# A change to a kernel

A Trainium2 kernel in Tile for eight cores. Each change is traced through the code before it is run; then its result is given, and at the end why.

## The inputs

From the reference program:

~~~python
kernel_name = 'mk_macaron_d1_jaxref_r4_5dcc6d'
~~~

The reference program's inputs, by name, type and shape, before any split over the cores:

~~~text
L0_attn_x: bfloat16 [2, 2048, 256]
L0_attn_Wq: bfloat16 [256, 256]
L0_attn_bq: bfloat16 [256]
L0_attn_Wk: bfloat16 [256, 256]
L0_attn_bk: bfloat16 [256]
L0_attn_Wv: bfloat16 [256, 256]
L0_attn_bv: bfloat16 [256]
L0_attn_Wo: bfloat16 [256, 256]
L0_attn_bo: bfloat16 [256]
L0_ffn_router_w: bfloat16 [4, 256]
L0_ffn_rn_g: bfloat16 [256]
L0_ffn_rn_b: bfloat16 [256]
L0_ffn_w1: bfloat16 [4, 256, 512]
L0_ffn_ln_g: bfloat16 [4, 512]
L0_ffn_ln_b: bfloat16 [4, 512]
L0_ffn_w2: bfloat16 [4, 512, 256]
L0_ffn_on_g: bfloat16 [256]
L0_ffn_on_b: bfloat16 [256]
~~~

## The kernel

This version passes the check below.

~~~python
import numpy as np
import ml_dtypes
from contextlib import ExitStack
import concourse.bass as bass
import concourse.tile as tile
from concourse import mybir
from concourse.libnrt import TRN2_NUM_CORES_PER_NODE, PhysicalAddress, get_dma_mask_from_physical, logical_to_physical_core_id
BF = mybir.dt.bfloat16
F32 = mybir.dt.float32
AF = mybir.ActivationFunctionType
ALU = mybir.AluOpType
AX = mybir.AxisListType
P = 128
D = 256
E = 4
HF = 512
NT = 4
EPS = 1e-5
def input_shard_spec():
    return {"L0_attn_x": ("core_a", ("core_b", "hbm"), None)}
N_ENG = 8
def _route(logical, node):
    phys = logical_to_physical_core_id(logical, node, trn_type="TRN2")
    rank = logical % 8
    root = logical_to_physical_core_id(logical - rank, node, trn_type="TRN2")
    legal = get_dma_mask_from_physical(phys, root)
    eng = [e for e in range(16) if legal >> e & 1][:N_ENG]
    assert len(eng) == N_ENG, (len(eng), phys, root)
    pa = PhysicalAddress.from_phys(root)
    return phys, (rank, pa.rid, pa.pnc, sum(1 << e for e in eng))
def _routes():
    tables = [dict(_route(lg, node) for lg in range(TRN2_NUM_CORES_PER_NODE)) for node in range(2)]
    same = tables[0] == tables[1]
    n = TRN2_NUM_CORES_PER_NODE * (1 if same else 2)
    def pick(arm):
        return tables[0 if same else arm.node_id_4 & 1][arm.pa.phys]
    return n, pick
def _consts():
    ident = np.eye(P)
    causal = (np.arange(P)[:, None] <= np.arange(P)[None, :]).astype(np.float64)
    blk = (np.arange(P)[:, None] // 16 == np.arange(P)[None, :] // 16).astype(np.float64)
    e0 = np.zeros((P, P))
    e0[0, :] = 1.0
    rt = (np.arange(P)[:, None] % 16 == np.arange(16)[None, :]).astype(np.float64)
    c = np.concatenate([ident, causal, blk, e0, rt], axis=1)
    return c.astype(ml_dtypes.bfloat16)
def _prefix_tables():
    out = np.zeros((8, P, P))
    for me in range(8):
        for r in range(8):
            if r // 4 == me // 4 and r < me:
                for n in range(16):
                    out[me, r * 16 + n, n::16] = 1.0
    return out.astype(ml_dtypes.bfloat16)
def kernel(tc, ins, outs):
    nc = tc.nc
    out = outs[0]
    x_d = ins["L0_attn_x"]
    consts_d = nc.inline_tensor(_consts(), name="consts")
    pref_d = nc.inline_tensor(_prefix_tables(), name="prefix")
    nc.scalar.preload_act_table_set("natural_log_exp_and_others")
    with ExitStack() as ctx:
        cp = ctx.enter_context(tc.tile_pool(name="cp", bufs=1))
        wk = ctx.enter_context(tc.tile_pool(name="wk", bufs=2))
        ps = ctx.enter_context(tc.tile_pool(name="ps", bufs=1, space=bass.MemoryType.PSUM))
        def bank(tag):
            return ps.tile([P, 512], F32, tag=tag, name=tag, bufs={"m": 4, "o": 2, "y": 2}[tag])
        def tbank(tag):
            return bank(tag)[:].bitcast(BF)
        pinned = [False]
        def mm(*args, **kw):
            i = nc.tensor.matmul(*args, **kw)
            if pinned[0]:
                tc.keep_in_program_order(i)
        def tr(*args, **kw):
            i = nc.tensor.transpose(*args, **kw)
            if pinned[0]:
                tc.keep_in_program_order(i)
        xb = cp.tile([P, NT, D], BF, name="xb")
        nc.sync.dma_start(out=xb[:], in_=x_d[0].rearrange("(t p) d -> p t d", p=P))
        cst = cp.tile([P, 4 * P + 16], BF, name="cst")
        nc.scalar.dma_start(out=cst[:], in_=consts_d[:, :])
        ident, causal, blk, e0 = (cst[:, i * P:(i + 1) * P] for i in range(4))
        rt = cst[:, 512:528]
        prm = cp.tile([16, P], BF, name="prm")
        nc.scalar.dma_start(out=prm[0:8], in_=ins["L0_ffn_router_w"].rearrange("e (k p) -> (e k) p", p=P))
        bt = cp.tile([P, HF], BF, name="bt")
        nc.scalar.dma_start(out=bt[:].rearrange("(e q) h -> e q h", q=32)[:, 0], in_=ins["L0_ffn_ln_b"][:, :])
        w1 = cp.tile([P, E, 2, HF], BF, name="w1")
        gb = cp.tile([P, E, HF], BF, name="gb")
        for e in range(E):
            nc.sync.dma_start(out=w1[:, e], in_=ins["L0_ffn_w1"][e].rearrange("(k p) h -> p k h", p=P))
            nc.sync.dma_start(out=gb[:, e], in_=ins["L0_ffn_ln_g"][e].partition_broadcast(P))
        nc.gpsimd.dma_start(out=prm[8:10], in_=ins["L0_ffn_rn_g"].rearrange("(k p) -> k p", p=P))
        nc.gpsimd.dma_start(out=prm[10:12], in_=ins["L0_ffn_rn_b"].rearrange("(k p) -> k p", p=P))
        nc.gpsimd.dma_start(out=prm[12:14], in_=ins["L0_attn_bq"].rearrange("(k p) -> k p", p=P))
        nc.gpsimd.dma_start(out=prm[14:16], in_=ins["L0_attn_bk"].rearrange("(k p) -> k p", p=P))
        w2 = cp.tile([P, E, 4, D], BF, name="w2")
        nc.sync.dma_start(out=w2[:].rearrange("p e c d -> p (e c) d"), in_=ins["L0_ffn_w2"].rearrange("e (c p) d -> p (e c) d", p=P))
        ong = cp.tile([P, D], BF, name="ong")
        onb = cp.tile([P, D], BF, name="onb")
        bob = cp.tile([P, D], BF, name="bob")
        nc.sync.dma_start(out=ong[:], in_=ins["L0_ffn_on_g"][:].partition_broadcast(P))
        nc.sync.dma_start(out=onb[:], in_=ins["L0_ffn_on_b"][:].partition_broadcast(P))
        nc.sync.dma_start(out=bob[:], in_=ins["L0_attn_bo"][:].partition_broadcast(P))
        wat = cp.tile([P, 4, 2, D], BF, name="wat")
        for i, n in enumerate(("Wk", "Wv", "Wq", "Wo")):
            nc.sync.dma_start(out=wat[:, i], in_=ins["L0_attn_" + n].rearrange("(o p) d -> p o d", p=P))
        kvb = cp.tile([P, 512], BF, name="kvb")
        nc.sync.dma_start(out=kvb[:, 0:256], in_=ins["L0_attn_bk"][:].partition_broadcast(P))
        nc.sync.dma_start(out=kvb[:, 256:512], in_=ins["L0_attn_bv"][:].partition_broadcast(P))
        pid = nc.sync.partition_id()
        rw = cp.tile([P, P], BF, name="rw")
        nc.sync.dma_start(out=rw[:], in_=pref_d[bass.ds(pid, 1), :, :].rearrange("o p f -> (o p) f"))
        zero = cp.tile([P, 512], BF, name="zero")
        nc.vector.memset(zero[:], 0.0)
        eps_t = cp.tile([P, 1], F32, name="eps_t")
        nc.vector.memset(eps_t[:], EPS)
        ones = cp.tile([P, 1], BF, name="ones")
        nc.vector.memset(ones[:], 1.0)
        rneg = cp.tile([P, E, P], BF, name="rneg")
        amat = cp.tile([P, E, P], BF, name="amat")
        nc.vector.memset(rneg[:], 0.0)
        for e in range(E):
            nc.vector.memset(rneg[32 * e:32 * e + 1, e], -1.0)
        stdt = cp.tile([P, 4, 2, P], BF, name="stdt")
        nc.vector.memset(stdt[:].rearrange("p a j q -> p (a j q)"), 0.0)
        onef = cp.tile([P, P], F32, name="onef")
        nc.vector.memset(onef[:], 1.0 / D)
        thr = cp.tile([P, 4, 4], F32, name="thr")
        nc.gpsimd.memset(thr[:], 0.0)
        for i in range(1, 4):
            nc.gpsimd.memset(thr[:, i, 0:i], 1e-37)
        def rsqrt(dst, src, scale=1.0):
            n = src.shape[-1]
            ln = wk.tile([P, n], F32, tag="ln%d" % n, name="ln", bufs=3)
            nc.scalar.activation(out=ln[:], in_=src, func=AF.Ln, bias=eps_t[:], scale=scale)
            nc.scalar.activation(out=dst, in_=ln[:], func=AF.Exp, scale=-0.5)
        def ln_a(src, hf):
            ts = [2 * hf, 2 * hf + 1]
            st = wk.tile([P, 2, 6], F32, tag="st", name="st")
            mv = wk.tile([P, 2, 2], F32, tag="mv", name="mv")
            r1 = wk.tile([P, 2], F32, tag="r1", name="r1")
            for j, t in enumerate(ts):
                nc.vector.bn_stats(out=st[:, j], in_=src[:, t])
                nc.vector.bn_aggr(out=mv[:, j], in_=st[:, j])
            rsqrt(r1[:], mv[:, :, 1])
            h = wk.tile([P, 2, D], BF, tag="h", name="h")
            for j, t in enumerate(ts):
                nc.vector.tensor_scalar(out=h[:, j], in0=src[:, t], scalar1=mv[:, j, 0:1], scalar2=r1[:, j:j + 1], op0=ALU.subtract, op1=ALU.mult)
            return h, mv, r1
        def ln_b(h, n=0):
            hT = wk.tile([P, 2, 256], BF, tag="hT", name="hT")
            tb = bank("m")
            warm(tb, n)
            tp = tb[:].bitcast(BF)
            for j in range(2):
                for k in range(2):
                    tr(tp[:, k * 256 + j * P:k * 256 + (j + 1) * P], h[:, j, k * P:(k + 1) * P], ident)
            nc.scalar.copy(out=hT[:].rearrange("p a b -> p (a b)"), in_=tp[:, 0:512])
            return hT
        def ln_ratio(mv, r1):
            u = wk.tile([P, 2], F32, tag="u", name="u")
            ratio = wk.tile([P, 2], F32, tag="ratio", name="ratio")
            nc.vector.tensor_tensor(out=u[:], in0=mv[:, :, 1], in1=r1[:], op=ALU.mult)
            nc.vector.tensor_tensor(out=u[:], in0=u[:], in1=r1[:], op=ALU.mult)
            rsqrt(ratio[:], u[:])
            return ratio
        def gather(cc, i, ts, x3, allx, outv):
            sl = slice(ts[0], ts[-1] + 1)
            n_arms, arms = _routes()
            for arm in tc.SwitchCoreId([mybir.EngineType.Pool, mybir.EngineType.SP], n=n_arms):
                rank, rid, pnc, mask = arms(arm)
                if rank == 0:
                    cc.wait_entry_barrier(synchronizes=[allx[:, :, sl]])
                    nc.sync.dma_start(out=outv[:, 0, sl], in_=x3[:, sl])
                    cc.wait_inc(cc.sems[i], 7 * N_ENG, acquire=[allx[:, 1:8, sl]])
                    for t in ts:
                        nc.sync.dma_start(out=outv[:, 1:8, t], in_=allx[:, 1:8, t])
                else:
                    cc.remote_dma(allx[:, rank, sl], x3[:, sl], remote_sem=cc.sems[i], pid=pnc, routing_id=rid, dma_engine_mask=mask)
        def warm(b, n):
            for i in range(n):
                mm(b[:], lhsT=zero[:, 0:P], rhs=zero[:], start=True, stop=True)
        for i in range(7):
            warm(bank("m"), 1)
        wc = cp.tile([P, E, 2, HF], BF, name="wc")
        w1g = cp.tile([P, E, 2, HF], BF, name="w1g")
        mneg = cp.tile([P, E, 2], F32, name="mneg")
        def prep_w(e):
            for k in range(2):
                wp = bank("m")
                if k == 0:
                    mm(wp[:], lhsT=amat[:, e], rhs=w1[:, e, 0], start=True, stop=True)
                else:
                    mm(wp[:], lhsT=rneg[:, e], rhs=w1[:, e, 0], start=True, stop=False)
                    mm(wp[:], lhsT=ident, rhs=w1[:, e, 1], start=False, stop=True)
                uc = wk.tile([P, HF], BF, tag="uc", name="uc", bufs=4)
                nc.scalar.activation(out=uc[:], in_=wp[:], func=AF.Copy, scale=-1.0 / HF, accum_out=mneg[:, e, k:k + 1])
                if e == 0:
                    nc.vector.scalar_tensor_tensor(out=w1g[:, e, k], in0=wp[:], scalar=mneg[:, e, k:k + 1], in1=gb[:, e], op0=ALU.add, op1=ALU.mult)
                nc.gpsimd.tensor_scalar(out=wc[:, e, k], in0=uc[:], scalar1=-float(HF), scalar2=mneg[:, e, k:k + 1], op0=ALU.mult, op1=ALU.add)
                if e:
                    nc.vector.tensor_tensor(out=w1g[:, e, k], in0=wc[:, e, k], in1=gb[:, e], op=ALU.mult)
            row = slice(32 * e, 32 * e + 1)
            nc.gpsimd.tensor_copy(out=w1g[row, e, 0], in_=bt[row])
        def spread(hT, eng):
            hx = wk.tile([P, E, 256], BF, tag="hx", name="hx")
            eng.tensor_copy(out=hx[:], in_=hT[:, 0:1].to_broadcast([P, E, 256]))
            return hx
        xT = cp.tile([P, 2, 512], BF, name="xT")
        xtp = tbank("m")
        for t in range(NT):
            for k in range(2):
                tr(xtp[:, k * 512 + t * P:k * 512 + (t + 1) * P], xb[:, t, k * P:(k + 1) * P], ident)
        h0 = ln_a(xb, 0)
        nc.scalar.copy(out=xT[:].rearrange("p a b -> p (a b)"), in_=xtp[:, 0:1024])
        hT0 = ln_b(h0[0])
        nc.vector.tensor_tensor(out=amat[:], in0=rneg[:], in1=ident.unsqueeze(1).to_broadcast([P, E, P]), op=ALU.add)
        prep_w(0)
        par = cp.tile([P, 2], F32, name="par")
        h1 = ln_a(xb, 1)
        hT1 = ln_b(h1[0])
        hx0 = spread(hT0, nc.vector)
        nc.vector.tensor_reduce(out=par[:], in_=blk.rearrange("p (g j f) -> p j g f", j=2, f=16), axis=AX.XY, op=ALU.max)
        prf = cp.tile([P, 16], F32, name="prf")
        prb = cp.tile([P, 12], BF, name="prb")
        wrf = prf[:, 0:8].rearrange("p (e k) -> p k e", k=2)
        wrb = prb[:, 0:8].rearrange("p (e k) -> p k e", k=2)
        rnb = prb[:, 10:12]
        bqkf = prf[:, 12:16].rearrange("p (a k) -> p a k", k=2)
        wg = cp.tile([P, 2, E], F32, name="wg")
        cb = cp.tile([P, 8], F32, name="cb")
        wgc = cp.tile([P, 2, E], F32, name="wgc")
        whl = cp.tile([P, 2, 2, E], BF, name="whl")
        bkp = cp.tile([P, 2], F32, name="bkp")
        ong5 = cp.tile([P, D], F32, name="ong5")
        onb5 = cp.tile([P, D], F32, name="onb5")
        def params(i):
            if i == 0:
                prt = tbank("m")
                tr(prt[:, 0:16], prm[:], ident[0:16, 0:16])
                nc.vector.tensor_copy(out=prf[:], in_=prt[:, 0:16])
                nc.vector.tensor_copy(out=prb[:], in_=prf[:, 0:12])
                for k in range(2):
                    nc.vector.tensor_scalar(out=wg[:, k], in0=wrf[:, k], scalar1=prf[:, 8 + k:9 + k], scalar2=None, op0=ALU.mult)
                nc.vector.tensor_scalar(out=bkp[:], in0=bqkf[:, 1], scalar1=par[:, 1:2], scalar2=None, op0=ALU.mult)
            if i == 1:
                cb_ps = bank("m")
                for k in range(2):
                    mm(cb_ps[:, 0:4], lhsT=rnb[:, k:k + 1].to_broadcast([P, P]), rhs=wrb[:, k], start=(k == 0), stop=(k == 1))
                for k in range(2):
                    mm(cb_ps[:, 4:8], lhsT=onef[:], rhs=wg[:, k], start=(k == 0), stop=(k == 1))
                nc.vector.tensor_copy(out=cb[:], in_=cb_ps[:, 0:8])
                nc.vector.tensor_tensor(out=wgc[:], in0=wg[:], in1=cb[:, 4:8].unsqueeze(1).to_broadcast([P, 2, E]), op=ALU.subtract)
                nc.vector.tensor_copy(out=whl[:, 0], in_=wgc[:])
                nc.vector.tensor_tensor(out=whl[:, 1], in0=wgc[:], in1=whl[:, 0], op=ALU.subtract)
        ln1 = [(hT0, hx0, lambda: ln_ratio(h0[1], h0[2]), h0[2]), (hT1, None, lambda: ln_ratio(h1[1], h1[2]), h1[2])]
        params(0)
        prep_w(1)
        params(1)
        x0b = cp.tile([P, NT, D], F32, name="x0b")
        def base1():
            nc.gpsimd.tensor_scalar(out=ong5[:], in0=ong[:], scalar1=0.5, scalar2=0.0, op0=ALU.mult, op1=ALU.add)
            nc.gpsimd.tensor_scalar(out=onb5[:], in0=onb[:], scalar1=0.5, scalar2=0.0, op0=ALU.mult, op1=ALU.add)
            for t in range(NT):
                nc.gpsimd.tensor_tensor(out=x0b[:, t], in0=xb[:, t], in1=onb5[:], op=ALU.add)
        def ffn(get_ln, src_b5, done, first, flush=None, hooks=[]):
            hx, aas, gts, lns, accs, grs, vps = {}, {}, {}, {}, {}, {}, {}
            hss, obs = [], {}
            def var(hf, e, js, tag="m"):
                if hf not in vps:
                    vps[hf] = wk.tile([P, 2, E, 2], F32, tag="var", name="var")
                raw = first and hf == 0
                for j in js:
                    vp = bank(tag)
                    on_act = j == 1 and (e < 2 or not raw)
                    wv = w1 if raw and not on_act else wc
                    for k in range(2):
                        mm(vp[:], lhsT=lns[hf][0][:, k, j * P:(j + 1) * P], rhs=wv[:, e, k], start=(k == 0), stop=(k == 1))
                    if on_act:
                        sq = wk.tile([P, HF], BF, tag="sq", name="sq")
                        nc.scalar.activation(out=sq[:], in_=vp[:], func=AF.Square, scale=HF ** -0.5, accum_out=vps[hf][:, j, e, 1:2])
                    else:
                        sv = wk.tile([P, 6], F32, tag="sv", name="sv", bufs=4)
                        nc.vector.bn_stats(out=sv[:], in_=vp[:])
                        nc.vector.bn_aggr(out=vps[hf][:, j, e], in_=sv[:])
            def std_a(hf):
                ph = hf if first else 2 + hf
                ln = wk.tile([P, 8], F32, tag="lns", name="lns")
                nc.scalar.activation(out=ln[:], in_=vps[hf][:, :, :, 1].rearrange("p j e -> p (j e)"), func=AF.Ln, bias=eps_t[:], scale=1.0)
                if hf == 0:
                    nc.scalar.activation(out=stdt[:, ph].rearrange("p j (e q) -> p j e q", q=32)[:, :, :, 0], in_=ln[:].rearrange("p (j e) -> p j e", j=2), func=AF.Exp, scale=0.5)
                gr = wk.tile([P, 2, E], F32, tag="gr", name="gr")
                nc.scalar.activation(out=gr[:].rearrange("p j e -> p (j e)"), in_=ln[:], func=AF.Exp, scale=-0.5)
                grs[hf] = gr
            def std_b(hf):
                ph = hf if first else 2 + hf
                sb = bank("m")
                if ph == 2:
                    warm(sb, 3)
                sp = sb[:].bitcast(BF)
                for j in range(2):
                    tr(sp[:, j * P:(j + 1) * P], stdt[:, ph, j], ident)
                for e in range(E):
                    row = slice(32 * e, 32 * e + 1)
                    dst = hss[0][row, e, 0] if hf else hx[0][row, e]
                    if e % 2:
                        nc.vector.tensor_copy(out=dst, in_=sp[row, 0:256])
                    else:
                        nc.scalar.copy(out=dst, in_=sp[row, 0:256])
            def prescale():
                hT = lns[1][0]
                sc = wk.tile([P, 2, E], BF, tag="sc", name="sc")
                nc.vector.tensor_tensor(out=sc[:], in0=grs[1][:], in1=gts[1][:], op=ALU.mult)
                hs = wk.tile([P, E, 2, 256], BF, tag="hs", name="hs")
                hss.append(hs)
                for p in range(2):
                    sp = bank("m")
                    for i in range(2):
                        for j in range(2):
                            mm(sp[:, (i * 2 + j) * P:(i * 2 + j + 1) * P], lhsT=sc[:, j, 2 * p + i:2 * p + i + 1].to_broadcast([P, P]), rhs=ident, start=True, stop=True)
                    sx = wk.tile([P, 2, 256], BF, tag="sx", name="sx")
                    nc.scalar.copy(out=sx[:].rearrange("p a f -> p (a f)"), in_=sp[:])
                    for i in range(2):
                        nc.vector.tensor_tensor(out=hs[:, 2 * p + i], in0=hT[:], in1=sx[:, i:i + 1].to_broadcast([P, 2, 256]), op=ALU.mult)
            def scales(hf):
                nc.vector.tensor_tensor(out=grs[hf][:], in0=grs[hf][:], in1=gts[hf][:], op=ALU.mult)
            def w1_part(u):
                hf, e = divmod(u, 4)
                hT = lns[hf][0]
                a = wk.tile([P, 4, 256], BF, tag="a", name="a", bufs=4)
                aas[u] = a
                for b in range(2):
                    hid = bank("m")
                    if not first and u == 0 and b == 0:
                        warm(hid, 2)
                    for cc in range(2):
                        c = 2 * b + cc
                        mm(hid[:, cc * 256:(cc + 1) * 256], lhsT=w1g[:, e, 1, c * P:(c + 1) * P], rhs=hss[0][:, e, 1] if hf else hT[:, 1], start=True, stop=False)
                        mm(hid[:, cc * 256:(cc + 1) * 256], lhsT=w1g[:, e, 0, c * P:(c + 1) * P], rhs=hss[0][:, e, 0] if hf else hx[0][:, e], start=False, stop=True)
                    dst = a[:, 2 * b:2 * b + 2].rearrange("p c f -> p (c f)")
                    if b == 0 or u in (0, 4, 5, 6, 7):
                        nc.scalar.activation(out=dst, in_=hid[:], func=AF.Relu)
                    else:
                        nc.vector.tensor_scalar(out=dst, in0=hid[:], scalar1=0.0, scalar2=None, op0=ALU.max)
            def router(hf):
                hT, _, get_ratio, r1 = lns[hf]
                ratio = get_ratio()
                lgp = bank("y")
                for j in range(2):
                    n = 0
                    for k in range(2):
                        lhs = xT[:, k, (2 * hf + j) * P:(2 * hf + j + 1) * P] if first else hT[:, k, j * P:(j + 1) * P]
                        for s in range(2):
                            mm(lgp[:, j * 4:(j + 1) * 4], lhsT=lhs, rhs=whl[:, s, k], start=(n == 0), stop=(n == 3))
                            n += 1
                if first:
                    rr = wk.tile([P, 2], F32, tag="rr", name="rr")
                    nc.vector.tensor_tensor(out=rr[:], in0=ratio[:], in1=r1[:], op=ALU.mult)
                else:
                    rr = ratio
                lg = wk.tile([P, 2, E], F32, tag="lg", name="lg")
                nc.vector.tensor_tensor(out=lg[:], in0=lgp[:, 0:8].rearrange("p (t e) -> p t e", e=4), in1=rr[:].unsqueeze(2).to_broadcast([P, 2, E]), op=ALU.mult)
                nc.vector.tensor_tensor(out=lg[:], in0=lg[:], in1=cb[:, 0:4].unsqueeze(1).to_broadcast([P, 2, E]), op=ALU.add)
                mx = wk.tile([P, 2], F32, tag="mx", name="mx")
                nc.vector.tensor_reduce(out=mx[:], in_=lg[:], axis=AX.X, op=ALU.max)
                nc.vector.tensor_tensor(out=lg[:], in0=lg[:], in1=mx[:].unsqueeze(2).to_broadcast([P, 2, E]), op=ALU.subtract)
                ex = wk.tile([P, 2, E], F32, tag="ex", name="ex")
                nc.scalar.activation(out=ex[:], in_=lg[:], func=AF.Exp)
                df = wk.tile([P, 2, 4, 4], F32, tag="df", name="df")
                for j in range(2):
                    nc.vector.tensor_tensor(out=df[:, j], in0=lg[:, j].unsqueeze(2).to_broadcast([P, 4, 4]), in1=lg[:, j].unsqueeze(1).to_broadcast([P, 4, 4]), op=ALU.subtract)
                nc.vector.tensor_tensor(out=df[:], in0=df[:], in1=thr[:].unsqueeze(1).to_broadcast([P, 2, 4, 4]), op=ALU.is_ge)
                wins = wk.tile([P, 2, E], F32, tag="wins", name="wins")
                nc.vector.tensor_reduce(out=wins[:], in_=df[:], axis=AX.X, op=ALU.add)
                zs = wk.tile([P, 2], F32, tag="zs", name="zs")
                nc.vector.tensor_reduce(out=zs[:], in_=ex[:], axis=AX.X, op=ALU.add)
                gt = wk.tile([P, 2, E], F32, tag="gt", name="gt")
                nc.vector.scalar_tensor_tensor(out=gt[:], in0=wins[:], scalar=2.5, in1=ex[:], op0=ALU.is_ge, op1=ALU.mult)
                s2 = wk.tile([P, 2], F32, tag="s2", name="s2")
                nc.vector.tensor_reduce(out=s2[:], in_=gt[:], axis=AX.X, op=ALU.add)
                nc.vector.scalar_tensor_tensor(out=s2[:], in0=zs[:], scalar=1e-8, in1=s2[:], op0=ALU.mult, op1=ALU.add)
                nc.vector.reciprocal(out=s2[:], in_=s2[:])
                nc.vector.tensor_tensor(out=gt[:], in0=gt[:], in1=s2[:].unsqueeze(2).to_broadcast([P, 2, E]), op=ALU.mult)
                gts[hf] = gt
                if hf:
                    nc.vector.tensor_copy(out=stdt[:, hf if first else 2 + hf].rearrange("p j (e q) -> p j e q", q=32)[:, :, :, 0], in_=gt[:])
            def w2_sum(u, j):
                e, a = u - 4, aas[u]
                if e == 0:
                    obs[j] = bank("o")
                for c in range(4):
                    mm(obs[j][:, 0:256], lhsT=a[:, c, j * P:(j + 1) * P], rhs=w2[:, e, c], start=(e == 0 and c == 0), stop=(e == 3 and c == 3))
            def out_ln(j):
                st = wk.tile([P, 6], F32, tag="sto", name="sto")
                mv = wk.tile([P, 2], F32, tag="mvo", name="mvo")
                r1 = wk.tile([P, 1], F32, tag="r1p", name="r1p")
                acc = wk.tile([P, D], F32, tag="acco", name="acco")
                nc.vector.bn_stats(out=st[:], in_=obs[j][:, 0:256])
                nc.vector.bn_aggr(out=mv[:], in_=st[:])
                rsqrt(r1[:], mv[:, 1:2])
                nc.vector.scalar_tensor_tensor(out=acc[:], in0=obs[j][:, 0:256], scalar=mv[:, 0:1], in1=ong5[:], op0=ALU.subtract, op1=ALU.mult)
                done(2 + j, acc[:], r1[:], src_b5)
            def w2_part(u):
                hf, e = divmod(u, 4)
                if e == 0:
                    accs[hf] = wk.tile([P, 2, D], F32, tag="acc", name="acc")
                acc, gt, a = accs[hf], grs[hf], aas[u]
                ob = bank("o")
                os_ = [ob[:, 0:256], ob[:, 256:512]]
                for j in range(2):
                    for c in range(4):
                        mm(os_[j], lhsT=a[:, c, j * P:(j + 1) * P], rhs=w2[:, e, c], start=(c == 0), stop=(c == 3))
                for j in range(2):
                    if e == 0:
                        nc.scalar.activation(out=acc[:, j], in_=os_[j], func=AF.Copy, scale=gt[:, j, e:e + 1])
                    elif e < 3:
                        tmp = wk.tile([P, D], F32, tag="tmp", name="tmp", bufs=4)
                        nc.scalar.activation(out=tmp[:], in_=os_[j], func=AF.Copy, scale=gt[:, j, e:e + 1])
                        nc.gpsimd.tensor_tensor(out=acc[:, j], in0=tmp[:], in1=acc[:, j], op=ALU.add)
                    else:
                        nc.vector.scalar_tensor_tensor(out=acc[:, j], in0=os_[j], scalar=gt[:, j, e:e + 1], in1=acc[:, j], op0=ALU.mult, op1=ALU.add)
                if e == 3:
                    st = wk.tile([P, 2, 6], F32, tag="st", name="st")
                    mv = wk.tile([P, 2, 2], F32, tag="mv", name="mv")
                    r1 = wk.tile([P, 2], F32, tag="r1o", name="r1o")
                    for j in range(2):
                        nc.vector.bn_stats(out=st[:, j], in_=acc[:, j])
                        nc.vector.bn_aggr(out=mv[:, j], in_=st[:, j])
                    rsqrt(r1[:], mv[:, :, 1])
                    for j in range(2):
                        nc.vector.scalar_tensor_tensor(out=acc[:, j], in0=acc[:, j], scalar=mv[:, j, 0:1], in1=ong5[:], op0=ALU.subtract, op1=ALU.mult)
                        done(j, acc[:, j], r1[:, j:j + 1], src_b5)
                    flush([0, 1])
            pinned[0] = False
            lns[0] = get_ln(0)
            if first:
                lns[1] = get_ln(1)
                for e in range(E):
                    var(0, e, [0], "oy"[e % 2])
                hx[0] = lns[0][1]
                for e in (2, 3, 0, 1):
                    var(0, e, [1], "oy"[e % 2])
                std_a(0)
                std_b(0)
                prep_w(2)
                router(0)
                scales(0)
                prep_w(3)
            else:
                hx[0] = lns[0][1]
                for e in range(E):
                    var(0, e, [0, 1])
                lns[1] = get_ln(1)
                std_a(0)
                std_b(0)
                router(0)
                scales(0)
            pinned[0] = True
            w1_part(0)
            var(1, 0, [0, 1])
            w1_part(1)
            var(1, 1, [0, 1])
            w2_part(0)
            router(1)
            var(1, 2, [0, 1])
            w1_part(2)
            w2_part(1)
            if first:
                base1()
            var(1, 3, [0, 1])
            std_a(1)
            w1_part(3)
            w2_part(2)
            prescale()
            for f in hooks:
                f()
            w2_part(3)
            std_b(1)
            w1_part(4)
            for u in (4, 5):
                w1_part(u + 1)
                w2_sum(u, 0)
                w2_sum(u, 1)
            w1_part(7)
            for j in range(2):
                w2_sum(6, j)
                w2_sum(7, j)
                out_ln(j)
                if not first:
                    flush([2 + j])
            if first:
                flush([2, 3])
        x1 = cp.tile([P, NT, D], F32, name="x1")
        x1o = cp.tile([P, NT, D], F32, name="x1o")
        def done1(t, acc, r1, b5):
            if r1 is None:
                nc.gpsimd.tensor_tensor(out=x1[:, t], in0=acc, in1=b5[:, t], op=ALU.add)
            else:
                nc.vector.scalar_tensor_tensor(out=x1[:, t], in0=acc, scalar=r1, in1=b5[:, t], op0=ALU.mult, op1=ALU.add)
        ve = cp.tile([P, NT, 2, 8, 2, 16], BF, name="ve")
        nc.gpsimd.memset(ve[:], 0.0)
        wt = cp.tile([P, 2, 4, D], BF, name="wt")
        def attn_weights():
            for ic in range(2):
                tp = tbank("m")
                for i in range(4):
                    for oc in range(2):
                        tr(tp[:, (i * 2 + oc) * P:(i * 2 + oc + 1) * P], wat[:, i, oc, ic * P:(ic + 1) * P], ident)
                nc.scalar.copy(out=wt[:, ic].rearrange("p i d -> p (i d)"), in_=tp[:, 0:1024])
        kv = cp.tile([P, NT, 512], BF, name="kv")
        qT = cp.tile([P, 2, 512], BF, name="qT")
        kT = cp.tile([P, 2, 2, 512], BF, name="kT")
        pfx = cp.tile([P, NT + 1, 2, P], BF, name="pfx")
        mine = cp.tile([16, D], BF, name="mine")
        every = cp.tile([P, D], BF, name="every")
        yT = cp.tile([P, 2, 512], BF, name="yT")
        mp = cp.tile([P, 2, D], BF, name="mp")
        pfxT = cp.tile([P, 2, 2, P], BF, name="pfxT")
        blk2 = blk.unsqueeze(1).to_broadcast([P, 2, P])
        hTs = {}
        lna = {}
        def attn_lna(ts):
            hf = ts[0] // 2
            lna[hf] = ln_a(x1, hf)[0]
        def attn_lnb(hf):
            hTs[hf] = ln_b(lna[hf], 2 * hf)
        def attn_kv(hf):
            hT = hTs[hf]
            for j in range(2):
                t = 2 * hf + j
                pt = bank("m")
                if hf and not j:
                    warm(pt, 2)
                for k in range(2):
                    mm(pt[:], lhsT=hT[:, k, j * P:(j + 1) * P], rhs=wt[:, k, 0:2].rearrange("p i d -> p (i d)"), start=(k == 0), stop=(hf == 1 and k == 1))
                if hf == 0:
                    mm(pt[:], lhsT=e0, rhs=kvb[:], start=False, stop=True)
                    nc.scalar.copy(out=kv[:, t], in_=pt[:])
                else:
                    nc.vector.tensor_tensor(out=kv[:, t], in0=pt[:], in1=kvb[:], op=ALU.add)
                vv = kv[:, t, 256:512].rearrange("p (g j f) -> p g j f", j=2, f=16)
                for jj in range(2):
                    nc.gpsimd.tensor_copy(out=ve[:, t, jj, :, jj], in_=vv[:, :, jj])
        def attn_send_a():
            sp = bank("m")
            for c in range(2):
                for t in range(NT):
                    mm(sp[:, c * P:(c + 1) * P], lhsT=kv[:, t, 256 + c * P:256 + (c + 1) * P], rhs=kv[:, t, c * P:(c + 1) * P], start=(t == 0), stop=(t == NT - 1))
            nc.vector.tensor_tensor(out=pfxT[:, 1], in0=sp[:, 0:256].rearrange("p (c f) -> p c f", c=2), in1=blk2, op=ALU.mult)
        def attn_send_b():
            cps = bank("m")
            mm(cps[0:16, 0:256], lhsT=rt, rhs=pfxT[:, 1].rearrange("p c f -> p (c f)"), start=True, stop=True)
            nc.vector.tensor_copy(out=mine[:], in_=cps[0:16, 0:256])
            inc = cc.remote_dma_broadcast_einops(every[:], mine[:], remote_sem=recv, repeat="R p f -> S (R p) f")
            cc.wait_inc(recv, inc, acquire=[every[:]])
        def attn_qk(hf):
            hT = hTs[hf]
            tok = slice(hf * 256, (hf + 1) * 256)
            pqk = [bank("m"), bank("m")]
            for c in range(2):
                for i, w in ((0, 0), (1, 2)):
                    for k in range(2):
                        mm(pqk[c][:, i * 256:(i + 1) * 256], lhsT=wt[:, k, w, c * P:(c + 1) * P], rhs=hT[:, k], start=(k == 0), stop=(k == 1))
            def on_act(c):
                nc.scalar.activation(out=kT[:, c, 1, tok], in_=pqk[c][:, 0:256], func=AF.Identity, bias=bkp[:, c:c + 1], scale=par[:, 1:2])
            def on_dve(c):
                nc.vector.tensor_scalar(out=kT[:, c, 0, tok], in0=pqk[c][:, 0:256], scalar1=bqkf[:, 1, c:c + 1], scalar2=par[:, 0:1], op0=ALU.add, op1=ALU.mult)
            on_act(0)
            nc.scalar.activation(out=qT[:, 0, tok], in_=pqk[0][:, 256:512], func=AF.Identity, bias=bqkf[:, 0, 0:1], scale=1.0)
            on_dve(1)
            on_dve(0)
            on_act(1)
            nc.scalar.activation(out=qT[:, 1, tok], in_=pqk[1][:, 256:512], func=AF.Identity, bias=bqkf[:, 0, 1:2], scale=1.0)
        def attn_state(hf):
            for n in ((1, 2) if hf == 0 else (3,)):
                sp = bank("m")
                for c in range(2):
                    for t in range(n):
                        mm(sp[:, c * P:(c + 1) * P], lhsT=kv[:, t, c * P:(c + 1) * P], rhs=kv[:, t, 256 + c * P:256 + (c + 1) * P], start=(t == 0), stop=(t == n - 1))
                nc.vector.tensor_tensor(out=pfx[:, n], in0=sp[:, 0:256].rearrange("p (c f) -> p c f", c=2), in1=blk2, op=ALU.mult)
        ams = {}
        def attn_scores(t):
            tok = slice(t * P, (t + 1) * P)
            scs = [bank("m" if g < 2 else "oy"[t % 2]) for g in range(4)]
            warm(scs[0], (4, 1, 2, 1)[t])
            for c in range(2):
                for j in range(2):
                    for g in range(4):
                        rows = slice(g * 32, (g + 1) * 32)
                        mm(scs[g][:, (c * 2 + j) * P:(c * 2 + j + 1) * P], lhsT=kT[rows, c, j, tok], rhs=qT[rows, c, tok], start=True, stop=True)
            for g in (2, 0, 3, 1):
                am = wk.tile([P, 4, P], BF, tag="am%d" % g, name="am")
                ams[t, g] = am
                if g < 2:
                    nc.vector.tensor_tensor(out=am[:], in0=scs[g][:].rearrange("p (a f) -> p a f", a=4), in1=causal.unsqueeze(1).to_broadcast([P, 4, P]), op=ALU.mult)
                else:
                    nc.scalar.copy(out=am[:].rearrange("p a f -> p (a f)"), in_=scs[g][:])
                    nc.gpsimd.affine_select(out=am[:], in_=am[:], pattern=[[0, 4], [1, P]], compare_op=ALU.is_ge, fill=0.0, base=0, channel_multiplier=-1)
        def attn_y(t):
            tok = slice(t * P, (t + 1) * P)
            yp = bank("y")
            warm(yp, 1)
            if t:
                for c in range(2):
                    mm(yp[:, c * P:(c + 1) * P], lhsT=pfx[:, t, c], rhs=qT[:, c, tok], start=(c == 0), stop=False, skip_group_check=True)
            for c in range(2):
                for j in range(2):
                    for g in range(4):
                        rows = slice(g * 32, (g + 1) * 32)
                        mm(yp[rows, c * P:(c + 1) * P], lhsT=ve[:, t, j, c * 4 + g].rearrange("p j f -> p (j f)"), rhs=ams[t, g][:, c * 2 + j], start=(t == 0 and c == 0 and j == 0), stop=(c == 1 and j == 1), skip_group_check=True)
            nc.scalar.copy(out=yT[:, :, tok], in_=yp[:, 0:256].rearrange("p (c f) -> p c f", c=2))
        def attn_out(hf):
            pt = bank("y")
            for j in range(2):
                t = 2 * hf + j
                sl = slice(j * D, (j + 1) * D)
                for c in range(2):
                    mm(pt[:, sl], lhsT=yT[:, c, t * P:(t + 1) * P], rhs=wt[:, c, 3], start=(c == 0), stop=False)
                mm(pt[:, sl], lhsT=e0, rhs=bob[:], start=False, stop=True)
            ts = slice(2 * hf, 2 * hf + 2)
            nc.vector.tensor_tensor(out=x1o[:, ts].rearrange("p t d -> p (t d)"), in0=pt[:], in1=x1[:, ts].rearrange("p t d -> p (t d)"), op=ALU.add)
        with tc.collective(replica_groups=[list(range(8))], shared_outs=[every[:]], sems=1) as cc:
            (recv,) = cc.sems
            ffn(lambda hf: ln1[hf], x0b, done1, True, attn_lna, [attn_weights])
            attn_lnb(0)
            attn_kv(0)
            attn_qk(0)
            with tc.high_priority():
                attn_lnb(1)
                attn_kv(1)
            attn_qk(1)
            with tc.high_priority():
                attn_send_a()
            attn_scores(0)
            with tc.high_priority():
                attn_send_b()
            attn_scores(1)
            attn_state(0)
            attn_y(0)
            attn_y(1)
        attn_scores(2)
        attn_state(1)
        attn_scores(3)
        attn_out(0)
        attn_y(2)
        attn_y(3)
        x2 = cp.tile([P, NT, D], F32, name="x2")
        x2b = cp.tile([P, NT, D], F32, name="x2b")
        gps = bank("m")
        warm(gps, 2)
        mm(gps[:, 0:256], lhsT=rw[:], rhs=every[:], start=True, stop=True)
        nc.vector.tensor_tensor(out=pfxT[:, 0], in0=gps[:, 0:256].rearrange("p (c f) -> p c f", c=2), in1=blk2, op=ALU.mult)
        attn_out(1)
        mps = [bank("o"), bank("o")]
        warm(mps[0], 2)
        for c in range(2):
            mm(mps[c][:, 0:D], lhsT=pfxT[:, 0, c], rhs=wt[:, c, 3], start=True, stop=True)
        nc.scalar.copy(out=mp[:, 0], in_=mps[0][:, 0:D])
        nc.vector.tensor_copy(out=mp[:, 1], in_=mps[1][:, 0:D])
        lnx = {}
        for hf in range(2):
            for j in range(2):
                pt = bank("m")
                t = 2 * hf + j
                for c in range(2):
                    mm(pt[:, j * D:(j + 1) * D], lhsT=qT[:, c, t * P:(t + 1) * P], rhs=mp[:, c], start=(c == 0), stop=(c == 1))
                nc.vector.tensor_tensor(out=x2[:, t], in0=pt[:, j * D:(j + 1) * D], in1=x1o[:, t], op=ALU.add)
            lnx[hf] = ln_a(x2, hf)
        def ln2(hf):
            h, mv, r1 = lnx[hf]
            hT = ln_b(h, 0 if hf else 6)
            return hT, None if hf else spread(hT, nc.vector), lambda: ln_ratio(mv, r1), r1
        def base2():
            for t in range(NT):
                nc.gpsimd.tensor_tensor(out=x2b[:, t], in0=x2[:, t], in1=onb5[:], op=ALU.add)
        x3 = cp.tile([P, NT, D], BF, name="x3")
        def done2(t, acc, r1, b5):
            if r1 is None:
                nc.gpsimd.tensor_tensor(out=x3[:, t], in0=acc, in1=b5[:, t], op=ALU.add)
            else:
                nc.vector.scalar_tensor_tensor(out=x3[:, t], in0=acc, scalar=r1, in1=b5[:, t], op0=ALU.mult, op1=ALU.add)
        allx = cp.tile([P, 8, NT, D], BF, name="allx")
        outv = out.rearrange("b s d -> (b s) d").rearrange("(r t p) d -> p r t d", p=P, t=NT)
        with tc.collective(replica_groups=[list(range(8))], shared_outs=[allx[:]], sems=3) as cc:
            ffn(ln2, x2b, done2, False, lambda ts: gather(cc, max(0, ts[0] - 1), ts, x3, allx, outv), [base2])
~~~

## The check

Each version is built for the chip and then run in the instruction-level simulator with its race detector on. The run must end, and the outputs must be finite and agree with the reference within bounds. A version can fail by a data race, a semaphore race, a deadlock, NaN or inf, wrong values, a read of memory that it has not written, or a refusal by the build. The simulator fills memory that was never written with NaN and refuses most reads of bytes that still belong to an earlier tile. Tile gives a tile its slot at its first write; tiles of one tag take their slots in the order in which the code first writes them, while other ready work may be reordered; a deadlock over slots is found when the kernel is built.

## Change 1, to the kernel above

~~~diff
--- before.py
+++ after.py
@@ -204,6 +204,25 @@
                     nc.vector.tensor_tensor(out=w1g[:, e, k], in0=wc[:, e, k], in1=gb[:, e], op=ALU.mult)
             row = slice(32 * e, 32 * e + 1)
             nc.gpsimd.tensor_copy(out=w1g[row, e, 0], in_=bt[row])
+        gram = cp.tile([P, E, 3, P], BF, name="gram")
+        wcts = {}
+        def gram_t(e):
+            wct = wk.tile([P, 4, 2, P], BF, tag="wct", name="wct", bufs=2)
+            wcts[e] = wct
+            tp = tbank("m")
+            for c in range(4):
+                for k in range(2):
+                    tr(tp[:, (c * 2 + k) * P:(c * 2 + k + 1) * P], wc[:, e, k, c * P:(c + 1) * P], ident)
+            nc.scalar.copy(out=wct[:].rearrange("p c k f -> p (c k f)"), in_=tp[:, 0:1024])
+        def gram_g(e):
+            wct = wcts[e]
+            ga = bank("m")
+            for c in range(4):
+                mm(ga[:, 0:256], lhsT=wct[:, c, 1], rhs=wct[:, c].rearrange("p k f -> p (k f)"), start=(c == 0), stop=(c == 3))
+            for c in range(4):
+                mm(ga[:, 256:384], lhsT=wct[:, c, 0], rhs=wct[:, c, 0], start=(c == 0), stop=(c == 3))
+            nc.scalar.copy(out=gram[:, e, 1:3].rearrange("p a f -> p (a f)"), in_=ga[:, 128:384])
+            nc.scalar.activation(out=gram[:, e, 0], in_=ga[:, 0:128], func=AF.Copy, scale=2.0)
         def spread(hT, eng):
             hx = wk.tile([P, E, 256], BF, tag="hx", name="hx")
             eng.tensor_copy(out=hx[:], in_=hT[:, 0:1].to_broadcast([P, E, 256]))
@@ -285,10 +304,31 @@
                         sv = wk.tile([P, 6], F32, tag="sv", name="sv", bufs=4)
                         nc.vector.bn_stats(out=sv[:], in_=vp[:])
                         nc.vector.bn_aggr(out=vps[hf][:, j, e], in_=sv[:])
+            tts = {}
+            def quad_u(hf, e):
+                hT = lns[hf][0]
+                up = bank("m")
+                if hf == 0:
+                    warm(up, 3 if e == 0 else 1)
+                mm(up[:, 0:256], lhsT=gram[:, e, 2], rhs=hT[:, 0], start=True, stop=False)
+                mm(up[:, 0:256], lhsT=gram[:, e, 0], rhs=hT[:, 1], start=False, stop=True)
+                mm(up[:, 256:512], lhsT=gram[:, e, 1], rhs=hT[:, 1], start=True, stop=True)
+                tts[hf, e] = wk.tile([P, 2, 256], BF, tag="tt", name="tt", bufs=4)
+                src = up
+                if hf == 1 or e % 2:
+                    src = wk.tile([P, 512], BF, tag="uq", name="uq")
+                    nc.scalar.copy(out=src[:], in_=up[:])
+                nc.vector.tensor_tensor(out=tts[hf, e][:].rearrange("p k f -> p (k f)"), in0=src[:], in1=hT[:].rearrange("p k f -> p (k f)"), op=ALU.mult)
+            def quad_o(hf, e):
+                if hf not in vps:
+                    vps[hf] = bank("y" if hf else "o")
+                for j in range(2):
+                    for k in range(2):
+                        mm(vps[hf][:, j * 4 + e:j * 4 + e + 1], lhsT=tts[hf, e][:, k, j * P:(j + 1) * P], rhs=ones[:], start=(k == 0), stop=(k == 1))
             def std_a(hf):
                 ph = hf if first else 2 + hf
                 ln = wk.tile([P, 8], F32, tag="lns", name="lns")
-                nc.scalar.activation(out=ln[:], in_=vps[hf][:, :, :, 1].rearrange("p j e -> p (j e)"), func=AF.Ln, bias=eps_t[:], scale=1.0)
+                nc.scalar.activation(out=ln[:], in_=vps[hf][:, :, :, 1].rearrange("p j e -> p (j e)") if first else vps[hf][:, 0:8], func=AF.Ln, bias=eps_t[:], scale=1.0 if first else 1.0 / HF)
                 if hf == 0:
                     nc.scalar.activation(out=stdt[:, ph].rearrange("p j (e q) -> p j e q", q=32)[:, :, :, 0], in_=ln[:].rearrange("p (j e) -> p j e", j=2), func=AF.Exp, scale=0.5)
                 gr = wk.tile([P, 2, E], F32, tag="gr", name="gr")
@@ -340,7 +380,7 @@
                         mm(hid[:, cc * 256:(cc + 1) * 256], lhsT=w1g[:, e, 1, c * P:(c + 1) * P], rhs=hss[0][:, e, 1] if hf else hT[:, 1], start=True, stop=False)
                         mm(hid[:, cc * 256:(cc + 1) * 256], lhsT=w1g[:, e, 0, c * P:(c + 1) * P], rhs=hss[0][:, e, 0] if hf else hx[0][:, e], start=False, stop=True)
                     dst = a[:, 2 * b:2 * b + 2].rearrange("p c f -> p (c f)")
-                    if b == 0 or u in (0, 4, 5, 6, 7):
+                    if b == 0 or u in (4, 5, 6, 7) or u == 0 and not first:
                         nc.scalar.activation(out=dst, in_=hid[:], func=AF.Relu)
                     else:
                         nc.vector.tensor_scalar(out=dst, in0=hid[:], scalar1=0.0, scalar2=None, op0=ALU.max)
@@ -444,38 +484,52 @@
                     var(0, e, [1], "oy"[e % 2])
                 std_a(0)
                 std_b(0)
-                prep_w(2)
                 router(0)
                 scales(0)
-                prep_w(3)
             else:
                 hx[0] = lns[0][1]
                 for e in range(E):
-                    var(0, e, [0, 1])
+                    quad_u(0, e)
+                    quad_o(0, e)
                 lns[1] = get_ln(1)
                 std_a(0)
                 std_b(0)
                 router(0)
                 scales(0)
             pinned[0] = True
-            w1_part(0)
-            var(1, 0, [0, 1])
-            w1_part(1)
-            var(1, 1, [0, 1])
-            w2_part(0)
-            router(1)
-            var(1, 2, [0, 1])
-            w1_part(2)
-            w2_part(1)
             if first:
+                w1_part(0)
+                prep_w(2)
+                var(1, 0, [0, 1])
+                w1_part(1)
+                prep_w(3)
+                w2_part(0)
+                var(1, 1, [0, 1])
+                router(1)
+                var(1, 2, [0, 1])
+                w1_part(2)
+                w2_part(1)
                 base1()
-            var(1, 3, [0, 1])
+                var(1, 3, [0, 1])
+            else:
+                w1_part(0)
+                quad_u(1, 0)
+                quad_u(1, 1)
+                w1_part(1)
+                quad_u(1, 2)
+                w2_part(0)
+                quad_o(1, 0)
+                quad_o(1, 1)
+                quad_u(1, 3)
+                router(1)
+                w1_part(2)
+                w2_part(1)
+                quad_o(1, 2)
+                quad_o(1, 3)
             std_a(1)
             w1_part(3)
             w2_part(2)
             prescale()
-            for f in hooks:
-                f()
             w2_part(3)
             std_b(1)
             w1_part(4)
@@ -483,6 +537,9 @@
                 w1_part(u + 1)
                 w2_sum(u, 0)
                 w2_sum(u, 1)
+                if u == 4:
+                    for f in hooks:
+                        f()
             w1_part(7)
             for j in range(2):
                 w2_sum(6, j)
@@ -531,8 +588,6 @@
             for j in range(2):
                 t = 2 * hf + j
                 pt = bank("m")
-                if hf and not j:
-                    warm(pt, 2)
                 for k in range(2):
                     mm(pt[:], lhsT=hT[:, k, j * P:(j + 1) * P], rhs=wt[:, k, 0:2].rearrange("p i d -> p (i d)"), start=(k == 0), stop=(hf == 1 and k == 1))
                 if hf == 0:
@@ -584,7 +639,6 @@
         def attn_scores(t):
             tok = slice(t * P, (t + 1) * P)
             scs = [bank("m" if g < 2 else "oy"[t % 2]) for g in range(4)]
-            warm(scs[0], (4, 1, 2, 1)[t])
             for c in range(2):
                 for j in range(2):
                     for g in range(4):
@@ -627,34 +681,41 @@
             attn_lnb(0)
             attn_kv(0)
             attn_qk(0)
+            gram_t(0)
             with tc.high_priority():
                 attn_lnb(1)
                 attn_kv(1)
             attn_qk(1)
             with tc.high_priority():
                 attn_send_a()
+            gram_g(0)
             attn_scores(0)
             with tc.high_priority():
                 attn_send_b()
+            gram_t(1)
             attn_scores(1)
             attn_state(0)
+            gram_g(1)
+            gram_t(2)
             attn_y(0)
+            attn_scores(2)
             attn_y(1)
-        attn_scores(2)
+        gram_g(2)
+        gram_t(3)
         attn_state(1)
         attn_scores(3)
         attn_out(0)
+        gram_g(3)
         attn_y(2)
         attn_y(3)
         x2 = cp.tile([P, NT, D], F32, name="x2")
         x2b = cp.tile([P, NT, D], F32, name="x2b")
         gps = bank("m")
-        warm(gps, 2)
         mm(gps[:, 0:256], lhsT=rw[:], rhs=every[:], start=True, stop=True)
         nc.vector.tensor_tensor(out=pfxT[:, 0], in0=gps[:, 0:256].rearrange("p (c f) -> p c f", c=2), in1=blk2, op=ALU.mult)
         attn_out(1)
         mps = [bank("o"), bank("o")]
-        warm(mps[0], 2)
+        warm(mps[0], 1)
         for c in range(2):
             mm(mps[c][:, 0:D], lhsT=pfxT[:, 0, c], rhs=wt[:, c, 3], start=True, stop=True)
         nc.scalar.copy(out=mp[:, 0], in_=mps[0][:, 0:D])
~~~

### Trace

1. Hunks in order.
   - After `prep_w`: `gram` (`cp`, [P, 4, 3, 128] BF), `wct` (`wk`, bufs 2), `gram_t` and `gram_g` on tag "m".
   - In `ffn`: `quad_u` (tag "m", `tt` bufs 4, `uq` bufs 2) and `quad_o` (`vps[hf]` becomes a bank, "o" or "y"). `std_a` picks its input and scale by `first`.
   - `w1_part`: the ReLU of u == 0 in the first pass, b == 1, goes to VectorE.
   - Body of `ffn`: `prep_w(2)` and `prep_w(3)` move later, the second pass uses quad, and `for f in hooks: f()` leaves its place before `w2_part(3)`.
   - Tail of `ffn`: the hooks run inside `for u in (4, 5)` when `u == 4`.
   - `attn_kv`, `attn_scores`, `gps`, `mps`: warm matmuls removed or reduced.
   - Attention order: gram calls interleaved, and `attn_scores(2)` moved ahead of `attn_y(1)` into the first collective.

2. Gram algebra. `wc[:, e, k]` is uc·(-HF) + mneg, which is the weight minus its row mean, so the variance is hᵀGh/512 with G = Wc·Wcᵀ. `lhsT=wct[:, c, 1]` against both k gives G10 in columns 0:128 and G11 in 128:256; the second group gives G00 in 256:384. The copies give gram1 = G11, gram2 = G00, gram0 = 2·G10. `quad_u` forms G00·h0 + 2·G01·h1 in 0:256 and G11·h1 in 256:512. Multiplying by hT and summing partitions with `ones` gives the quadratic form. Column `j * 4 + e` matches `"p (j e)"`, and `scale=1.0 / HF` supplies the division. Row 32e is zero in `wc`, and hT itself is not overwritten (`hx` and `hss` take the std rows). The formula is sound; bf16 rounding of G averages over 65536 terms, so no large error is visible.

3. Writers of the new operands. `ones` has `nc.vector.memset(ones[:], 1.0)`. `wc[e]` is written for all four experts in the first `ffn`, before any `gram_t`. Each `gram_g(e)` follows `gram_t(e)`, and all four precede the second `ffn`. Closed by `gram_g(3)` after `attn_out(0)`.

4. PSUM groups. Is a partial sum cut by a later start in its bank? The Trainium skill's PSUM page states that a first matmul clears the bits of the whole 2 KiB bank in its quadrants. In `gram_g` four matmuls finish columns 0:256 before the 256:384 group starts; in `quad_u` the 0:256 group has its stop before 256:512 starts; in `quad_o` each column runs k = 0, 1 and stops. Data of finished columns stays. GpSimd gets no PSUM operand. The bf16 transposes write 1024 two-byte slots, 2048 bytes, exactly one bank. Nothing fails.

5. Slots. `vps[0]` holds one "o" until `std_a(0)`, before any `w2_part` of that pass. `vps[1]` holds one "y" from `quad_o(1, 0)` to `std_a(1)`, and `router(1)` takes the other. `tt`: quad_u(1, 0) to (1, 3) use four slots, and the four of hf 0 were consumed by `quad_o(0, e)`. `wct`: `gram_t(2)` reuses e = 0's slot, read by `gram_g(0)` earlier in the code. `am` tags have two slots: `attn_scores(2)` needs t = 0's, read by `attn_y(0)`, which stands before it. "m" holds four, and each gram bank is evacuated by a ScalarE copy. No cycle appears.

6. Space. Added per partition: 3072 + 4096 + 4096 + 2048 = 13312 bytes. The `cp` tiles come to about 123 KB and the large `wk` tags to about 50 KB, so the sum is near 190 KB against roughly 208 KiB. It fits.

7. Moved `prep_w`. Does the first pass read `wc[2]`, `wc[3]`, `w1g[2]` or `w1g[3]` early? `var(0, e, ...)` has `raw` true, and for e = 2, 3 `on_act` is false, so `w1` is read; `on_act` with e = 0, 1 reads `wc[0]` and `wc[1]`, prepared earlier. `var(1, 0)` and `var(1, 1)` use experts 0 and 1. `var(1, 2)` and `w1_part(2)` follow `prep_w(3)`. Closed.

8. Removed warm matmuls only wrote zeros ahead of matmuls with `start=(k == 0)` or `start=True`; no result depended on them.

9. Moved hooks, first pass: `[attn_weights]` writes `wt`. Its first reader is `attn_kv(0)`, after the whole `ffn`. `src_b5` is `x0b`, written by `base1()`, which is called after `w2_part(1)` and so before `w2_part(3)`. This pass closes.

10. Moved hooks, second pass: `[base2]`. The only writer of `x2b` is `nc.gpsimd.tensor_tensor(out=x2b[:, t], in0=x2[:, t], in1=onb5[:], op=ALU.add)` for t = 0 to 3, inside `base2`. Who reads it? `ffn(ln2, x2b, done2, False, ...)` passes it as `src_b5`. In `w2_part(3)`, divmod(3, 4) gives hf = 0, e = 3, so the `if e == 3` branch runs `done(j, acc[:, j], r1[:, j:j + 1], src_b5)` for j = 0, 1. `done2` has r1 not None and issues `in1=b5[:, t]`, that is `x2b[:, 0]` and `x2b[:, 1]`.

11. Could the order still be saved? The new sequence is `prescale()`, `w2_part(3)`, `std_b(1)`, `w1_part(4)`, then u = 4: `w1_part(5)`, `w2_sum(4, 0)`, `w2_sum(4, 1)`, `base2`. The reads of `x2b[:, 0:2]` are therefore traced before the only write. Dependencies follow traced order, so the later write waits on the read as a WAR rather than feeding it. There is no other writer: `x2b = cp.tile(...)` only declares it, and `base1` writes `x0b`. The read meets a tile without a first write, hence without a slot or data. Tokens 2 and 3 are read by `out_ln`, after `base2`, and are fine.

12. Remaining: the second pass keeps `hx[0]` from `ln2(0)`'s `spread`. `flush([0, 1])` sends `x3` tokens 0 and 1, which carry the bad base. No semaphore count changes (`7 * N_ENG`, three sems).

13. Weighing. The gram path, bank use, slots and `prep_w` order hold. The certain fault on every schedule is the read of `x2b[:, 0]` and `x2b[:, 1]` in `done2` before `base2` writes them. It should surface as a read of unwritten memory; NaN in `x3` would be the secondary appearance of the same fault.

Verdict before the run: it reads memory that it has not written, or goes out of bounds (chance of passing: 3 in 100).

### Result

The version read memory that it had not written, or went out of bounds.

~~~text
concourse.bass_interp.WorkerFailure: Worker process crashed during simulation: 1 (exit code 1), 2 (exit code 1), 3 (exit code 1), 4 (exit code 1), 5 (exit code 1), 6 (exit code 1), 7 (exit code 1), 8 (exit code 1)
Worker 1 raised RuntimeError: Attempt to read data for sbuf tensor x2b_1246 (id: 187) accessed memory that's uninitialized
(The other workers' errors are in this exception's `raised`, and on stderr.)
~~~

## Trying a fix

Steps 10 and 11 found this fault: worker 1's uninitialized sbuf tensor `x2b_1246` is their `x2b`, and the exception lists workers 1 to 8. Only the second pass needs its hook before `w2_part(3)`; `attn_weights` can keep its new place at `u == 4`.

~~~diff
--- before.py
+++ after.py
@@ -531,4 +531,7 @@
             w2_part(2)
             prescale()
+            if not first:
+                for f in hooks:
+                    f()
             w2_part(3)
             std_b(1)
@@ -538,5 +541,5 @@
                 w2_sum(u, 0)
                 w2_sum(u, 1)
-                if u == 4:
+                if first and u == 4:
                     for f in hooks:
                         f()
~~~

`base2` now writes all four slices of `x2b` before `done2` reads any, and each pass runs its hook once. `onb5` comes from the first pass and `x2` is complete before the second. No tile, semaphore count or PSUM bank is added. What remains is what the crash may have hidden: a value error from the bf16 Gram matrices, or a late race report. Both look unlikely beside the closed read. Chance of passing: 88 in 100.

The patched version passed the check.

The pass confirms that `x2b` was the fault; no chip ran the patched version. The patch cures it: `base2` writes before `done2` reads. It gives up the later place of the second-pass hook, which is back right after `prescale()`, while `attn_weights` keeps its new one. The second-pass branch after `quad_o(1, 3)` would serve as well. Neither hunk was tested alone.

## Why change 1 failed

The deciding rule comes from the code and the stated check: a read must follow a write in traced order, because a write traced later is ordered behind the read and cannot feed it. Before the change, the hooks stood between `prescale()` and `w2_part(3)`, ahead of the first read in either pass.

By the code, a chip would be harmed too: token tiles 0 and 1 of `x3` would take leftover SBUF bytes as their base (not run).

The trace in hindsight. Steps 10 and 11 decided it, and the result confirms the kind of failure.

Step 13 holds: it expected a read of unwritten memory, with NaN in `x3` only secondary, and the simulator refused the read itself.

Step 3 misplaces two writers. `prep_w(0)` and `prep_w(1)` stand ahead of the first `ffn`, and only `prep_w(2)` and `prep_w(3)` run inside it. All four still precede the first `gram_t`, so its conclusion stands.

Step 2 is incomplete in "the weight minus its row mean". Through `amat` and `rneg`, `prep_w` first subtracts row 32e of `w1[:, e, 0]` from every row, which is why that row is zero in `wc`. The normalized rows sum to zero over the features up to rounding, so the quadratic form is unchanged up to rounding.

Step 5 holds: `gram_g(0)` precedes `gram_t(2)`, which reuses e = 0's `wct` slot. Its `tt` count holds too: four tiles for hf 0, consumed one by one, then four for hf 1.

Step 6 rests on rounded totals ("about 123 KB", "about 50 KB"); its added 13312 bytes recounts correctly as 3072 + 4096 + 4096 + 2048. The build reached simulation, which settles the doubts over space and slot deadlock in steps 5 and 6. The patched version keeps the gram lines unchanged and passed, so the outputs computed through them agree within the check's bounds.

To carry over. When a callback list shared by two passes of one function is moved, list what each pass's callback writes and check that its new place still precedes that pass's first read, here `src_b5` in `w2_part(3)`.
